# A change to a kernel

A Trainium2 kernel in raw Bass. Each change is traced through the code before it is run; then its result is given, and at the end why.

## The inputs

From the reference program:

~~~python
kernel_name = 'mk_adj_resnorm_d4_adj_r2_aa1e63'
~~~

The reference program's inputs, by name, type and shape:

~~~text
x: float32 [2048, 256]
adj: float32 [2048, 2048]
L0_gnn_W: float32 [8, 256, 32]
L0_gnn_b: float32 [8, 32]
L1_gnn_W: float32 [256, 1024]
L1_gnn_a: float32 [4, 512, 1]
L2_gnn_W1: float32 [512, 256]
L2_gnn_b1: float32 [256]
L2_gnn_W2: float32 [512, 256]
L2_gnn_b2: float32 [256]
L3_gnn_W: float32 [256, 256]
~~~

## The kernel

This version passes the check below.

~~~python
import math
from contextlib import ExitStack
import concourse.bass as bass
from concourse import mybir
def graph_stack(nc, x_in, adj_in, w0_in, b0_in, w1_in, a_in, w2a_in, b1_in, w2b_in, b2_in, w3_in, out):
    F32, F16, BF16 = mybir.dt.float32, mybir.dt.float16, mybir.dt.bfloat16
    ALU, ACT, AX = mybir.AluOpType, mybir.ActivationFunctionType, mybir.AxisListType
    P = 128
    N, D = x_in.shape
    T = N // P
    H, A2 = a_in.shape[0], a_in.shape[1]
    K2 = D // P
    KI = 2 * K2 * P
    R = 4
    CH = R * P
    PAIRS = (N // CH) * (H // 2)
    STEPS = PAIRS * T
    PW = D + 2
    WS = 64.0
    LCAP = 6 * math.log(2.0)
    SLOPE = 0.01
    EPS = 1e-5
    AHEAD = 3
    NL = 16
    LW = N // (NL // 2)
    JH = T // 2
    FIRST_CASTS = 6
    ctx = ExitStack()
    with ctx:
        def sb(name, shape, dt):
            return ctx.enter_context(nc.sbuf_tensor(name, shape, dt))
        def sem(name):
            return ctx.enter_context(nc.semaphore(name))
        adj = sb("adj", [P, T, N], BF16)
        x = sb("x", [P, T, D], F32)
        arena = sb("arena", [P, 2 * T * H * PW // 2], F32)
        w0 = sb("w0", [P, 2, K2, D], F16)
        w1 = sb("w1", [P, 2, K2, H * D], F16)
        w2a = sb("w2a", [P, 2, K2, 2 * D], F16)
        w2b = sb("w2b", [P, 2, K2, 2 * D], F16)
        w3 = sb("w3", [P, 2, K2, D], F16)
        rho = sb("rho", [P, 2, 2, CH], F32)
        ring_e = sb("ring_e", [P, 2, CH], F32)
        ring_a = sb("ring_a", [P, 2, 2, CH], F32)
        ring_hl = sb("ring_hl", [P, 4, 2, 2, CH], F16)
        ident = sb("ident", [P, P], F16)
        stat = sb("stat", [P, R, 6], F32)
        mv = sb("mv", [P, R, 2], F32)
        veps = sb("veps", [P, R], F32)
        rstd = sb("rstd", [P, R], F32)
        epsv = sb("epsv", [P, 1], F32)
        held = sb("held", [P, 1], F32)
        total = sb("total", [P, R, D], F32)
        b12 = w0[:, :, :, :].rearrange("p a k f -> p (a k f)").bitcast(F32).rearrange("p (a f) -> p a f", a=2)
        bias0 = total[:, R - 1, :]
        neghalf = sb("neghalf", [P, T], F32)
        deg = sb("deg", [P, T], F32)
        degp = sb("degp", [P, T], F32)
        dis = sb("dis", [P, T], F32)
        disw = sb("disw", [P, T], F32)
        wa = sb("wa", [P, K2, 2, H], F32)
        was = sb("was", [P, 2, K2, 2, H], F16)
        dall = sb("dall", [P, T, H], F32)
        dmx = sb("dmx", [P, H], F32)
        dmb = sb("dmb", [P, H], F32)
        bias_g = sb("bias_g", [P, H], F32)
        bias_b = sb("bias_b", [P, H], F32)
        gam = sb("gam", [P, H, T], F32)
        bet = sb("bet", [P, H, T], F32)
        betw = sb("betw", [P, H, T], F32)
        bet4 = sb("bet4", [P, H, T], F32)
        rden = sb("rden", [P, 2 * R], F32)
        ps = ctx.enter_context(nc.psum_tensor("ps", [P, 8, 512], F32))
        s_dram = nc.dram_tensor("s_scratch", [H, N], F32, kind="Internal").ap()
        def part(base, words, dt, text, **kw):
            v = base[:, words[0]:words[1]]
            if dt is not F32:
                v = v.bitcast(dt)
            return v.rearrange(text, **kw) if text else v
        PSET = T * 2 * PW // 2
        pset = [part(arena, (s * PSET, (s + 1) * PSET), F16, "p (t q f) -> p t q f", t=T, q=2) for s in range(2)]
        own = part(arena, (2 * PSET, 2 * PSET + T * D), F32, "p (t f) -> p t f", t=T)
        hid = part(arena, (2 * PSET + T * D, 2 * PSET + 2 * T * D), F32, "p (t f) -> p t f", t=T)
        STAGES = 4
        SW = JH * LW
        stage = part(arena, (PSET, PSET + STAGES * SW), F32, "p (s w) -> p s w", s=STAGES)
        w1f = part(arena, (PSET + STAGES * SW, PSET + STAGES * SW + K2 * H * D), F32, "p (k h f) -> p k h f", k=K2, h=H)
        o = PSET + STAGES * SW + K2 * H * D
        w1ff = w1f.rearrange("p k h f -> p k (h f)")
        abc = part(arena, (o, o + H * A2), F32, "p (h s f) -> p h s f", h=H, s=2)
        VW = T * H * PW // 2
        val = [part(arena, (s * VW, (s + 1) * VW), F16, "p (t h f) -> p t h f", t=T, h=H) for s in range(2)]
        a_flat = ring_a[:, :, :, :].rearrange("p a b c -> p (a b c)")
        xs = part(a_flat, (0, R * D), F16, "p (s q f) -> p s q f", s=R, q=2)
        w0f = part(a_flat, (R * D, R * D + K2 * D), F32, "p (k f) -> p k f", k=K2)
        w3f = part(a_flat, (R * D + K2 * D, R * D + 2 * K2 * D), F32, "p (k f) -> p k f", k=K2)
        r_flat = rho[:, :, :, :].rearrange("p a b c -> p (a b c)")
        w2af = part(r_flat, (0, 4 * D), F32, "p (s k f) -> p k s f", s=2, k=K2)
        w2bf = part(r_flat, (4 * D, 8 * D), F32, "p (s k f) -> p k s f", s=2, k=K2)
        srow = r_flat[0:H, :]
        prod = ring_e[:, :, :].rearrange("p a (h f) -> p (a h) f", f=D)
        xt = ring_hl[:, :, :, :, :].rearrange("p a b c d -> p (a b c d)").rearrange("p (t c) -> p t c", t=T)
        tbank = [ps[:, 4 + b, 0:KI // 2].bitcast(F16) for b in range(2)]
        ld_x = [sem(f"ld_x{i}") for i in range(R)]
        ld_adj = [sem(f"ld_adj{i}") for i in range(STAGES)]
        ld_w0, ld_w3, ld_w1, ld_w2a, ld_w2b, ld_a, ld_b, ld_b12 = (sem(n) for n in (
            "ld_w0", "ld_w3", "ld_w1", "ld_w2a", "ld_w2b", "ld_a", "ld_b", "ld_b12"))
        s_cast, s_cast_act = sem("s_cast"), sem("s_cast_act")
        s_id0, s_id, s_one, s_nh = sem("s_id0"), sem("s_id"), sem("s_one"), sem("s_nh")
        s_wh, s_wl = sem("s_wh"), sem("s_wl")
        s_prod, s_wa, s_wah, s_was = sem("s_prod"), sem("s_wa"), sem("s_wah"), sem("s_was")
        s_xb = sem("s_xb")
        s_hi, s_lo = sem("s_hi"), sem("s_lo")
        s_t, s_xt = sem("s_t"), sem("s_xt")
        s_w, s_ph, s_c = sem("s_w"), sem("s_ph"), sem("s_c")
        s_acc, s_sum = sem("s_acc"), sem("s_sum")
        s_deg, s_degp, s_dis, s_disw = sem("s_deg"), sem("s_degp"), sem("s_dis"), sem("s_disw")
        s_u, s_v, s_h = sem("s_u"), sem("s_v"), sem("s_h")
        s_stat, s_aggr, s_ve, s_rstd, s_norm = (sem(n) for n in ("s_stat", "s_aggr", "s_ve", "s_rstd", "s_norm"))
        s_dmx, s_dmb, s_bias, s_gb, s_bw, s_bh, s_bl = (sem(n) for n in (
            "s_dmx", "s_dmb", "s_bias", "s_gb", "s_bw", "s_bh", "s_bl"))
        s_ht, s_yh, s_yl = sem("s_ht"), sem("s_yh"), sem("s_yl")
        s_srow = sem("s_srow")
        ld_rho = [sem(f"ld_rho{i}") for i in range(2)]
        s_rx, s_rho = sem("s_rx"), sem("s_rho")
        s_e, s_a, s_ah = sem("s_e"), sem("s_a"), sem("s_ah")
        s_al = [sem("s_al_dve"), sem("s_al_pool")]
        s_mm = sem("s_mm")
        s_z = sem("s_z")
        s_rd, s_ev = sem("s_rd"), sem("s_ev")
        s_out = sem("s_out")
        def tiles(eng, lo, hi, body):
            t = lo
            while t % R and t < hi:
                body(t, t % R)
                t += 1
            if hi - t > R:
                with eng.Fori(t // R, hi // R) as r:
                    for u in range(R):
                        body(r * R + u, u)
            else:
                for u in range(t, hi):
                    body(u, u % R)
        def pairs(eng, body, after):
            body(0, 0)
            with eng.Fori(0, PAIRS // 2 - 1) as c:
                body(c * 2 + 1, 1)
                body(c * 2 + 2, 0)
            body(PAIRS - 1, 1)
            after(PAIRS - 1)
        def cast_done(n):
            if n < FIRST_CASTS:
                return s_cast, 2 * (n + 1)
            return (s_cast, 2 * FIRST_CASTS + n - FIRST_CASTS + 2) if n % 2 == 0 else (s_cast_act, n - FIRST_CASTS + 1)
        def cast_of(n):
            src = stage[:, n % STAGES, :].rearrange("p (j w) -> p j w", j=JH)
            return adj[:, (n % 2) * JH:(n % 2 + 1) * JH, (n // 2) * LW:(n // 2 + 1) * LW], src
        at = bass.ds
        block = ctx.enter_context(nc.Block())
        @block.sync
        def _(sp):
            xr = x_in.rearrange("(t p) d -> p t d", p=P)
            for r in range(R):
                sp.dma_start(x[:, r * R:(r + 1) * R, :], xr[:, r * R:(r + 1) * R, :]).then_inc(ld_x[r], 16)
            sp.dma_start(bias0, b0_in.rearrange("(a n) -> a n", a=1).partition_broadcast(P)).then_inc(ld_b, 16)
            adj_n = adj_in.rearrange("c h p w -> (c h) p w")
            for s in range(STAGES):
                sp.dma_start(stage[:, s, :], adj_n[s]).then_inc(ld_adj[s], 16)
            sp.dma_start(w1f, w1_in.rearrange("(k p) (h f) -> p k h f", p=P, h=H)).then_inc(ld_w1, 16)
            sp.dma_start(abc.rearrange("p h s f -> p (h s f)"),
                         a_in.rearrange("h f a -> a (h f)").partition_broadcast(P)).then_inc(ld_a, 16)
            sp.dma_start(part(r_flat, (0, 4 * D), F32, "p (c f) -> p c f", c=4),
                         w2a_in.rearrange("(c p) f -> p c f", p=P)).then_inc(ld_w2a, 16)
            sp.dma_start(part(r_flat, (4 * D, 8 * D), F32, "p (c f) -> p c f", c=4),
                         w2b_in.rearrange("(c p) f -> p c f", p=P)).then_inc(ld_w2b, 16)
            sp.dma_start(w3f, w3_in.rearrange("(k p) f -> p k f", p=P)).then_inc(ld_w3, 16)
            for n in range(STAGES, NL):
                sp.wait_ge(*cast_done(n - STAGES))
                sp.dma_start(stage[:, n % STAGES, :], adj_n[n]).then_inc(ld_adj[n % STAGES], 16)
            sp.wait_ge(s_ph, 2 * T)
            sp.dma_start(s_dram, srow).then_inc(s_srow, 16)
            sp.wait_ge(s_srow, 16)
            def load_rho(chunk, b):
                for hh in range(2):
                    sp.dma_start(rho[:, b, hh, :], s_dram[2 * b + hh:2 * b + hh + 1, at(chunk * CH, CH)]
                                 .partition_broadcast(P)).then_inc(ld_rho[b], 16)
            load_rho(0, 0)
            load_rho(0, 1)
            with sp.Fori(1, N // CH) as c:
                for b in range(2):
                    sp.wait_ge(s_a, c * (2 * T) + (b - 1) * T)
                    load_rho(c, b)
            def store(t, u):
                sp.wait_ge(s_norm, t + (3 * T + 1))
                sp.dma_start(out.rearrange("(t p) d -> t p d", p=P)[at(t, 1)].rearrange("a p d -> p (a d)"),
                             x[:, at(t, 1), :].rearrange("p a d -> p (a d)")).then_inc(s_out, 16)
            tiles(sp, 0, T, store)
            sp.wait_ge(s_out, 16 * T)
        prep_w = {0: w0, 2: w2a, 3: w2b, 4: w3}
        def tile_of(buf, t):
            return buf[:, at(t, 1), :].rearrange("p a f -> p (a f)")
        @block.scalar
        def _(act):
            act.dma_start(w0f, w0_in.rearrange("(k p) h e -> p k (h e)", p=P)).then_inc(ld_w0, 16)
            act.wait_ge(ld_w0, 16)
            nc.scalar.activation(w0[:, 0, :, :], w0f, ACT.Copy, scale=WS).then_inc(s_wh, 1)
            def split_hi(k, t, u, src, ready):
                ready(act)
                if not (k == 0 and isinstance(t, int) and t < R):
                    act.wait_ge(s_t, t + (k * T - R + 1))
                nc.scalar.activation(xs[:, u, 0, :], tile_of(src, t), ACT.Copy).then_inc(s_hi, 1)
            def take_t(k, t, u):
                act.wait_ge(s_t, t + (k * T + 1))
                nc.scalar.activation(tile_of(xt, t), tbank[u % 2], ACT.Copy).then_inc(s_xt, 1)
            def take_p(k, t, u):
                act.wait_ge(s_w, t + (k * T + 1))
                b = ps[:, 6 + u % 2, :]
                if k == 1:
                    nc.scalar.activation(srow[:, at(t * P, P)], b[0:H, P:2 * P], ACT.Copy, scale=1 / WS)\
                      .then_inc(s_ph, 1)
                    return
                dst = pset[k % 2][:, at(t, 1), 0, 0:D].rearrange("p a f -> p (a f)")
                src = b[:, D:2 * D] if k in (2, 3) else b[:, 0:D]
                nc.scalar.activation(dst, src, ACT.Copy, scale=disw[:, at(t, 1)] if k == 4 else 1 / WS)\
                  .then_inc(s_ph, 1)
            def joint(k, src, ready):
                for t in range(AHEAD):
                    split_hi(k, t, t, src, lambda e: ready(e, t))
                for t in range(1 + AHEAD - 1, T + AHEAD + 1):
                    if t < T:
                        split_hi(k, t, t % R, src, lambda e: ready(e, t))
                    if t - AHEAD < T:
                        take_t(k, t - AHEAD, (t - AHEAD) % R)
                    if t - AHEAD > 0:
                        take_p(k, t - AHEAD - 1, (t - AHEAD - 1) % R)
            def lagged(k, first=0):
                def one(t, u):
                    take_t(k, t, u)
                    take_p(k, t, u)
                tiles(act, first, T, one)
            joint(0, x, lambda e, t: e.wait_ge(ld_x[t // R], 16))
            act.wait_ge(s_w, T)
            for n, bi in enumerate((b1_in, b2_in)):
                act.dma_start(b12[:, n, :], bi.rearrange("(a n) -> a n", a=1).partition_broadcast(P)).then_inc(ld_b12, 16)
            for buf, src, s in ((w2a, w2af, ld_w2a), (w2b, w2bf, ld_w2b)):
                act.wait_ge(s, 16)
                nc.scalar.activation(buf[:, 0, :, :].rearrange("p k (s f) -> p k s f", s=2), src, ACT.Copy, scale=WS)\
                  .then_inc(s_wh, 1)
            def cast_n(n):
                act.wait_ge(ld_adj[n % STAGES], (n // STAGES + 1) * 16)
                nc.scalar.activation(*cast_of(n), ACT.Copy).then_inc(s_cast_act, 2)
            act.wait_ge(s_wa, 4 * K2)
            nc.scalar.activation(was[:, 0], wa[:, :, :, :], ACT.Copy, scale=WS).then_inc(s_wah, 1)
            act.wait_ge(ld_w1, 16)
            nc.scalar.activation(w1[:, 0, :, :], w1ff, ACT.Copy, scale=WS).then_inc(s_wh, 1)
            act.wait_ge(ld_w3, 16)
            nc.scalar.activation(w3[:, 0, :, :], w3f, ACT.Copy, scale=WS).then_inc(s_wh, 1)
            cast_n(FIRST_CASTS + 1)
            for t in range(R + 1):
                take_t(1, t, t % R)
                if t == 0:
                    act.wait_ge(s_wl, 3)
                take_p(1, t, t % R)
                if t > 0:
                    cast_n(FIRST_CASTS + 1 + 2 * t)
            lagged(1, R + 1)
            act.wait_ge(s_bias, 2)
            for h in range(H):
                nc.scalar.activation(bet[:, h, :], dall[:, :, h], ACT.Exp, scale=SLOPE, bias=bias_b[:, h:h + 1])\
                  .then_inc(s_gb, 1)
            for h in range(H):
                nc.scalar.activation(gam[:, h, :], dall[:, :, h], ACT.Exp, scale=1 - SLOPE, bias=bias_g[:, h:h + 1])\
                  .then_inc(s_gb, 1)
            def rho_exp(p, b):
                chunk16 = p // 2 if isinstance(p, int) else None
                act.wait_ge(ld_rho[b], 32 * (chunk16 + 1) if chunk16 is not None else (p + (2 - b)) * 16)
                if isinstance(p, int) and p < 2:
                    pass
                for hh in range(2):
                    h = 2 * b + hh
                    ins = nc.scalar.activation(rho[:, b, hh, :], rho[:, b, hh, :], ACT.Exp, scale=-(1 - SLOPE),
                                               bias=bias_g[:, h:h + 1])
                ins.then_inc(s_rx, 1)
            act.wait_ge(s_bw, 1)
            def value_hi(t, u):
                for half in range(2):
                    act.wait_ge(s_ht, t * 2 + (half + 1))
                    for hh in range(2):
                        h = 2 * half + hh
                        ins = nc.scalar.activation(
                            val[0][:, at(t, 1), h, 0:D].rearrange("p a f -> p (a f)"),
                            ps[:, 2 * u + half, hh * D:(hh + 1) * D], ACT.Copy, scale=betw[:, h, at(t, 1)])
                    ins.then_inc(s_yh, 1)
            tiles(act, 0, T - R, value_hi)
            rho_exp(0, 0)
            def exp_adj(p, q, jt):
                chunk = (p - q) // 2 if isinstance(p, int) else None
                n = p * T + jt
                if not isinstance(n, int) or n >= 2:
                    act.wait_ge(s_a, n - 1)
                col = chunk * CH if chunk is not None else (p - q) * (CH // 2)
                nc.scalar.activation(ring_e[:, jt % 2, :], adj[:, jt, at(col, CH)], ACT.Exp).then_inc(s_e, 1)
            def att_hi(p, jt):
                act.wait_ge(s_a, p * T + (jt + 1))
                if jt > 3:
                    act.wait_ge(s_mm, p * (T - 1) + (jt - 3))
                elif isinstance(p, int) and p == 0:
                    act.wait_ge(s_ht, 2 * R * (jt + 1))
                elif jt == 3:
                    act.wait_ge(s_z, p * (2 * R))
                else:
                    act.wait_ge(s_mm, p * (T - 1) + (jt - 2))
                nc.scalar.activation(ring_hl[:, jt % 4, 0], ring_a[:, jt % 2], ACT.Copy).then_inc(s_ah, 1)
            exp_adj(0, 0, 0)
            exp_adj(0, 0, 1)
            att_hi(0, 0)
            tiles(act, T - R, T, value_hi)
            def pair(p, q):
                for jt in range(T):
                    if isinstance(p, int) and p == 0 and jt < 2:
                        continue
                    exp_adj(p, q, jt)
                    if jt > 0:
                        att_hi(p, jt - 1)
                    elif not isinstance(p, int) or p > 0:
                        att_hi(p - 1, T - 1)
                    if jt == 8 and not (isinstance(p, int) and p == PAIRS - 1):
                        rho_exp(p + 1, 1 - q)
            pairs(act, pair, lambda p: att_hi(p, T - 1))
            act.wait_ge(s_al[0], STEPS // 2)
            act.wait_ge(s_al[1], STEPS // 2)
            joint(2, x, lambda e, t: e.wait_ge(s_norm, t + (T + 1)))
            lagged(3)
            lagged(4)
        @block.tensor
        def _(pe):
            def transpose(k, t, u):
                pe.wait_ge(s_lo, t + (k * T + 1))
                if not (isinstance(t, int) and k == 0 and t < 2):
                    pe.wait_ge(s_xt, t + (k * T - 1))
                for c in range(2 * K2):
                    ins = nc.tensor.transpose(tbank[u % 2][:, c * P:(c + 1) * P],
                                              xs[:, u, c // K2, (c % K2) * P:(c % K2 + 1) * P], ident[:, :])
                ins.then_inc(s_t, 1)
            TERMS = [(0, 0), (0, 1), (1, 0)]
            def project(k, t, u):
                pe.wait_ge(s_xt, t + (k * T + 1))
                if not (isinstance(t, int) and k == 0 and t < 2):
                    pe.wait_ge(s_c, t + (k * T - 1))
                if k == 2 and isinstance(t, int) and t < 2:
                    pe.wait_ge(s_ev, 2 * R * (PAIRS - 1) + 7 + t)
                xtt = tile_of(xt, t)
                bank = ps[:, 6 + u % 2, :]
                def xpart(a, kk):
                    return xtt[:, (a * K2 + kk) * P:(a * K2 + kk + 1) * P]
                steps = [(a, b, kk) for kk in range(K2) for a, b in TERMS]
                if k == 1:
                    for n, (a, b, kk) in enumerate(steps):
                        nc.tensor.matmul(bank[:, 0:H], xpart(a, kk), was[:, b, kk, 1, :],
                                         start=(n == 0), stop=(n == len(steps) - 1))
                    for n, (a, b, kk) in enumerate(steps):
                        ins = nc.tensor.matmul(bank[0:H, P:2 * P], was[:, b, kk, 0, :], xpart(a, kk),
                                               start=(n == 0), stop=(n == len(steps) - 1))
                    ins.then_inc(s_w, 1)
                    return
                w = prep_w[k]
                width = w.shape[3]
                for n, (a, b, kk) in enumerate(steps):
                    ins = nc.tensor.matmul(bank[:, 0:width], xpart(a, kk), w[:, b, kk, :],
                                           start=(n == 0), stop=(n == len(steps) - 1))
                ins.then_inc(s_w, 1)
            def agg_step(a, k, it, bank, j, done):
                width = D + 1 if a == 0 else D
                pp = pset[k % 2]
                lhs = adj[:, j, at(it * P, P)]
                nc.tensor.matmul(ps[:, bank, 0:width], lhs, pp[:, j, 0, 0:width], start=(j == 0), stop=False)
                ins = nc.tensor.matmul(ps[:, bank, 0:D], lhs, pp[:, j, 1, 0:D], start=False, stop=(j == T - 1))
                if done:
                    ins.then_inc(s_acc, 1)
            def group0(a, k, js):
                for j in js:
                    pe.wait_ge(s_c, k * T + j + 1)
                    for it in range(R):
                        if j == 0 and a > 0:
                            pe.wait_ge(s_sum, (a - 1) * T + T - R + it + 1)
                        agg_step(a, k, it, it, j, j == T - 1)
            def joint(k, a, before_agg):
                transpose(k, 0, 0)
                for t in range(T):
                    if t + 1 < T:
                        transpose(k, t + 1, (t + 1) % R)
                    project(k, t, t % R)
                    if t == T - R:
                        before_agg()
                    if t >= T - R:
                        j0 = (T // R) * (t - T + R)
                        group0(a, k, range(j0 - 1 if j0 else 0, j0 + R - 1))
                group0(a, k, [T - 1])
            def rest(a, knext, ready):
                k = (0, 2, 3, 4)[a]
                def one(t, u):
                    ready(t, u)
                    pe.wait_ge(s_sum, t + (a * T - R + 1))
                    for j in range(T):
                        if j == 4 and knext is not None and not (isinstance(t, int) and t == R):
                            project(knext, t - R - 1, (u - 1) % R)
                        agg_step(a, k, t, u, j, j == T - 1)
                    if knext is not None:
                        transpose(knext, t - R, u)
                one(R, 0)
                tiles(pe, R + 1, T, one)
            def tail(k, a):
                e = T - R
                plan = [([0, 1, 2], e, e - 1), ([3, 4], e + 1, e), ([5, 6], e + 2, e + 1),
                        ([7, 8], e + 3, e + 2), ([9, 10], None, e + 3), (list(range(11, T)), None, None)]
                for js, tt, tp in plan:
                    group0(a, k, js)
                    if tt is not None:
                        transpose(k, tt, tt % R)
                    if tp is not None:
                        project(k, tp, tp % R)
            pe.wait_ge(s_id, 1)
            pe.wait_ge(s_wl, 1)
            joint(0, 0, lambda: (pe.wait_ge(*cast_done(2 * R * P // LW - 1)), pe.wait_ge(s_one, 1)))
            def cast_ready(t, u):
                pe.wait_ge(s_cast, t + (FIRST_CASTS + 2 - u % 2))
                if not isinstance(t, int) or t >= FIRST_CASTS:
                    pe.wait_ge(s_cast_act, t + (2 - FIRST_CASTS - u % 2))
                if isinstance(t, int) and t == R + 1:
                    pe.wait_ge(s_was, 1)
            rest(0, 1, cast_ready)
            def values_half(t, u, half):
                xtt = tile_of(xt, t)
                if not (isinstance(t, int) and t < R):
                    pe.wait_ge(s_yl, t * 2 + (half + 1 - 2 * R))
                steps = [(a, b, kk) for kk in range(K2) for a, b in TERMS]
                for n, (a, b, kk) in enumerate(steps):
                    ins = nc.tensor.matmul(ps[:, 2 * u + half, :], xtt[:, (a * K2 + kk) * P:(a * K2 + kk + 1) * P],
                                           w1[:, b, kk, half * 512:(half + 1) * 512],
                                           start=(n == 0), stop=(n == len(steps) - 1))
                ins.then_inc(s_ht, 1)
            def values(t, u):
                for half in range(2):
                    values_half(t, u, half)
            pe.wait_ge(s_wl, 5)
            transpose(1, T - R, 0)
            project(1, T - R - 1, R - 1)
            for n in range(R):
                pe.wait_ge(s_sum, T - R + n + 1)
                values_half(n // 2, n // 2, n % 2)
                project(1, T - R + n, n)
                if n < R - 1:
                    transpose(1, T - R + n + 1, n + 1)
            pe.wait_ge(s_xt, 2 * T)
            values(2, 2)
            pe.wait_ge(s_c, 2 * T)
            values(3, 3)
            tiles(pe, R, T, values)
            pe.wait_ge(s_bl, 1)
            def pair(p, q):
                first = isinstance(p, int) and p == 0
                for jt in range(T):
                    pe.wait_ge(s_al[jt % 2], p * (T // 2) + (jt // 2 + 1))
                    for b in range(2 * R):
                        hh, it = b // R, b % R
                        if jt == 0 and first:
                            pe.wait_ge(s_yl, 2 * T - 2 * R + b + 1)
                        if jt == 0 and not first:
                            pe.wait_ge(s_ev, p * (2 * R) + (b + 1 - 2 * R))
                        h = 2 * q + hh
                        hi = ring_hl[:, jt % 4, 0, hh, it * P:(it + 1) * P]
                        lo = ring_hl[:, jt % 4, 1, hh, it * P:(it + 1) * P]
                        acc = ps[:, b, 0:D + 1]
                        nc.tensor.matmul(acc, hi, val[0][:, jt, h, 0:D + 1], start=(jt == 0), stop=False)
                        nc.tensor.matmul(acc, hi, val[1][:, jt, h, 0:D + 1], start=False, stop=False)
                        ins = nc.tensor.matmul(acc, lo, val[0][:, jt, h, 0:D + 1], start=False, stop=(jt == T - 1))
                        if jt == T - 1:
                            ins.then_inc(s_z, 1)
                    if jt < T - 1:
                        ins.then_inc(s_mm, 1)
            pairs(pe, pair, lambda p: None)
            pe.wait_ge(s_ev, 2 * R * (PAIRS - 1) + 6)
            joint(2, 1, lambda: None)
            rest(1, 3, lambda t, u: None)
            tail(3, 2)
            rest(2, 4, lambda t, u: None)
            tail(4, 3)
            rest(3, None, lambda t, u: None)
        @block.vector
        def _(dve):
            dve.wait_ge(s_wh, 1)
            nc.vector.scalar_tensor_tensor(w0[:, 1, :, :], w0f, WS, w0[:, 0, :, :], op0=ALU.mult, op1=ALU.subtract)\
              .then_inc(s_wl, 1)
            def cast_n(n):
                dve.wait_ge(ld_adj[n % STAGES], (n // STAGES + 1) * 16)
                nc.vector.tensor_copy(*cast_of(n)).then_inc(s_cast, 2)
            def split_lo(k, t, u, src):
                dve.wait_ge(s_hi, t + (k * T + 1))
                nc.vector.tensor_sub(xs[:, u, 1, :], tile_of(src, t), xs[:, u, 0, :]).then_inc(s_lo, 1)
            def take(k, t, u):
                dve.wait_ge(s_ph, t + (k * T + 1))
                b = ps[:, 6 + u % 2, :]
                if k == 1:
                    nc.vector.tensor_scalar(tile_of(dall, t), b[:, 0:H], 1 / WS, None, ALU.mult).then_inc(s_c, 1)
                    return
                hi = pset[k % 2][:, at(t, 1), 0, 0:D].rearrange("p a f -> p (a f)")
                lo = pset[k % 2][:, at(t, 1), 1, 0:D].rearrange("p a f -> p (a f)")
                ot = tile_of(own, t)
                if k in (2, 3):
                    nc.vector.scalar_tensor_tensor(ot, b[:, 0:D], 1 / WS, b12[:, k - 2, :],
                                                   op0=ALU.mult, op1=ALU.add)
                if k == 4:
                    nc.vector.tensor_scalar(ot, b[:, 0:D], disw[:, at(t, 1)], None, ALU.mult)
                src = b[:, D:2 * D] if k in (2, 3) else b[:, 0:D]
                nc.vector.scalar_tensor_tensor(lo, src, disw[:, at(t, 1)] if k == 4 else 1 / WS, hi,
                                               op0=ALU.mult, op1=ALU.subtract).then_inc(s_c, 1)
            def hold(s, value):
                dve.wait_ge(s, value)
                nc.vector.memset(held[:, :], 0.0)
            def statistics(l, slot):
                nc.vector.bn_stats(stat[:, slot, :], total[:, slot, :]).then_inc(s_stat, 1)
                hold(s_stat, l + 1)
                nc.vector.bn_aggr(mv[:, slot, :], stat[:, slot, :]).then_inc(s_aggr, 1)
            def normalise(l, slot, xt_):
                dve.wait_ge(s_rstd, l + 1)
                nc.vector.tensor_scalar(xt_, total[:, slot, :], mv[:, slot, 0:1], rstd[:, slot:slot + 1],
                                        ALU.subtract, ALU.mult).then_inc(s_norm, 1)
            def stages(a, k, t, u):
                q, l = t + a * T, t + (a - 2) * T
                acc, xt_, ot, ht_, tot = ps[:, u, 0:D], tile_of(x, t), tile_of(own, t), tile_of(hid, t), total[:, u, :]
                def first():
                    if a == 0 and isinstance(t, int) and t == 0:
                        dve.wait_ge(s_xb, T)
                    dve.wait_ge(s_acc, q + 1)
                    if a == 0:
                        nc.vector.tensor_copy(deg[:, at(t, 1)], ps[:, u, D:D + 1]).then_inc(s_deg, 1)
                        nc.vector.tensor_tensor(tot, acc, xt_, ALU.add).then_inc(s_sum, 1)
                    else:
                        nc.vector.tensor_tensor(ht_ if a == 1 else ot, acc, ot, ALU.add).then_inc(s_sum, 1)
                def relu():
                    dve.wait_ge(s_sum, q + 1)
                    if a == 1:
                        nc.vector.tensor_scalar(ht_, ht_, 0.0, None, ALU.max).then_inc(s_h, 1)
                    elif a == 2:
                        nc.vector.scalar_tensor_tensor(ot, ot, 0.0, ht_, op0=ALU.max, op1=ALU.add).then_inc(s_u, 1)
                    else:
                        nc.vector.tensor_scalar(ot, ot, dis[:, at(t, 1)], 0.0, ALU.mult, ALU.max).then_inc(s_u, 1)
                def residual():
                    dve.wait_ge(s_u, l + 1)
                    if a == 2:
                        nc.vector.scalar_tensor_tensor(tot, ot, 0.0, xt_, op0=ALU.max, op1=ALU.add).then_inc(s_v, 1)
                    else:
                        nc.vector.tensor_tensor(tot, ot, xt_, ALU.add).then_inc(s_v, 1)
                def stats():
                    if a == 0:
                        dve.wait_ge(s_sum, q + 1)
                    else:
                        dve.wait_ge(s_v, l + 1)
                    nc.vector.bn_stats(stat[:, u, :], tot).then_inc(s_stat, 1)
                def aggregate_stats():
                    hold(s_stat, q + 1)
                    nc.vector.bn_aggr(mv[:, u, :], stat[:, u, :]).then_inc(s_aggr, 1)
                out_ = [first]
                if a > 0:
                    out_.append(relu)
                if a > 1:
                    out_.append(residual)
                if a != 1:
                    out_ += [stats, aggregate_stats]
                late_ = [lambda: normalise(q, u, xt_)] if a != 1 else []
                def split():
                    dve.wait_ge(s_t, t + (k * T - R + 1))
                    if a == 1:
                        dve.wait_ge(s_h, t + 1)
                        nc.vector.tensor_scalar(xs[:, u, 0, :], ht_, 0.0, None, ALU.max).then_inc(s_hi, 1)
                    else:
                        nc.vector.tensor_scalar(xs[:, u, 0, :], tot, mv[:, u, 0:1], rstd[:, u:u + 1],
                                                ALU.subtract, ALU.mult).then_inc(s_hi, 1)
                if k is not None:
                    late_ += [split, lambda: split_lo(k, t, u, hid if a == 1 else x)]
                return out_, late_
            def first_sums(a, k):
                lines = [sum(stages(a, k, t, t), []) for t in range(R)]
                for s, st in enumerate(lines[0]):
                    st()
                    if 0 < s < R:
                        lines[s][0]()
                for line in lines[len(lines[0]):]:
                    line[0]()
                rows = len(lines[0])
                for s in range(1, rows + 1):
                    for t in (1, 2):
                        if 1 <= s - (t - 1) < rows:
                            lines[t][s - (t - 1)]()
                for st in lines[3][1:]:
                    st()
            def other_sums(a, k, fill={}):
                def one(t, u):
                    early, late_ = stages(a, k, t, u)
                    for st in early:
                        st()
                    if k is not None:
                        take(k, t - R, u)
                    if isinstance(t, int) and t in fill:
                        fill[t]()
                    for st in late_:
                        st()
                for t in fill:
                    one(t, t % R)
                tiles(dve, R + len(fill), T, one)
                if k is not None:
                    for t in range(T - R, T):
                        take(k, t, t % R)
            def sum_products(n):
                dve.wait_ge(s_prod, n + 1)
                heads = slice(2 * (n % 2), 2 * (n % 2) + 2)
                nc.vector.reduce_sum(wa[:, n // 4, n // 2 % 2, heads], prod[:, heads], axis=AX.X).then_inc(s_wa, 1)
            CASTS_AT = {5: 0, 7: 1, 9: 2, 11: 3, T - 2: 4, T - 1: 5, T: 6}
            SUMS_AT = {T - 3: (0, 1, 2, 3), T - 2: (4, 5), T - 1: (6, 7)}
            for t in range(T + AHEAD + 1):
                if t < T:
                    dve.wait_ge(ld_x[t // R], 16)
                    split_lo(0, t, t % R, x)
                if t > AHEAD:
                    take(0, t - AHEAD - 1, (t - AHEAD - 1) % R)
                if t - AHEAD in CASTS_AT:
                    cast_n(CASTS_AT[t - AHEAD])
                for n in SUMS_AT.get(t - AHEAD, ()):
                    sum_products(n)
            def weight_lo(n, buf, src, halves=range(K2)):
                dve.wait_ge(s_wh, n + 1)
                for kk in halves:
                    hi, lo = buf[:, 0, kk, :], buf[:, 1, kk, :]
                    if n in (1, 2):
                        hi, lo = (v.rearrange("p (s f) -> p s f", s=2) for v in (hi, lo))
                    ins = nc.vector.scalar_tensor_tensor(lo, src[:, kk], WS, hi, op0=ALU.mult, op1=ALU.subtract)
                if kk == K2 - 1:
                    ins.then_inc(s_wl, 1)
            def was_lo():
                dve.wait_ge(s_wah, 1)
                nc.vector.scalar_tensor_tensor(was[:, 1], wa[:, :, :, :], WS, was[:, 0],
                                               op0=ALU.mult, op1=ALU.subtract).then_inc(s_was, 1)
            fill = {0: was_lo, 1: lambda: weight_lo(2, w2b, w2bf), 2: lambda: cast_n(8), 3: lambda: cast_n(10),
                    4: lambda: weight_lo(3, w1, w1ff), 5: lambda: cast_n(12), 6: lambda: cast_n(14),
                    7: lambda: weight_lo(4, w3, w3f)}
            lines = [stages(0, 1, t, t) for t in range(R)]
            for line in lines:
                line[0][0]()
            for t, (early, late_) in enumerate(lines):
                for st in early[1:]:
                    st()
                fill[t]()
                for st in late_:
                    st()
                if t == 0:
                    weight_lo(1, w2a, w2af)
            other_sums(0, 1, {t: fill[t] for t in range(R, 2 * R)})
            dve.wait_ge(s_c, 2 * T)
            nc.vector.reduce_max(dmx[:, :], dall[:, :, :].rearrange("p t h -> p h t"), axis=AX.X).then_inc(s_dmx, 1)
            dve.wait_ge(s_dmb, 1)
            nc.vector.tensor_scalar(bias_b[:, :], dmb[:, :], -SLOPE, None, ALU.mult).then_inc(s_bias, 1)
            nc.vector.tensor_scalar(bias_g[:, :], dmb[:, :], -(1 - SLOPE), LCAP, ALU.mult, ALU.add).then_inc(s_bias, 1)
            dve.wait_ge(s_gb, H)
            nc.vector.tensor_scalar(betw[:, :, :], bet[:, :, :], 1 / WS, None, ALU.mult).then_inc(s_bw, 1)
            nc.vector.tensor_scalar(bet4[:, :, :], bet[:, :, :], float(H), None, ALU.mult).then_inc(s_bw, 1)
            dve.wait_ge(s_bw, 2)
            def value_lo(t, u):
                for half in range(2):
                    dve.wait_ge(s_yh, t * 2 + (half + 1))
                    for hh in range(2):
                        h = 2 * half + hh
                        ins = nc.vector.scalar_tensor_tensor(
                            val[1][:, at(t, 1), h, 0:D].rearrange("p a f -> p (a f)"),
                            ps[:, 2 * u + half, hh * D:(hh + 1) * D], betw[:, h, at(t, 1)],
                            val[0][:, at(t, 1), h, 0:D].rearrange("p a f -> p (a f)"),
                            op0=ALU.mult, op1=ALU.subtract)
                    ins.then_inc(s_yl, 1)
            value_lo(0, 0)
            b4 = bet4[:, :, :].rearrange("p h t -> p t h")
            nc.vector.tensor_copy(val[0][:, :, :, D], b4).then_inc(s_bh, 1)
            dve.wait_ge(s_bh, 1)
            nc.vector.tensor_tensor(val[1][:, :, :, D], b4, val[0][:, :, :, D], ALU.subtract).then_inc(s_bl, 1)
            for t in range(1, R):
                value_lo(t, t)
            tiles(dve, R, T - R, value_lo)
            dve.wait_ge(s_gb, 2 * H)
            def cap_rho(p, b):
                dve.wait_ge(s_rx, p + 1)
                nc.vector.tensor_scalar(rho[:, b], rho[:, b], math.exp(LCAP), None, ALU.min).then_inc(s_rho, 1)
            cap_rho(0, 0)
            def weights(p, q, jt):
                n = p * T + jt
                if jt == 0:
                    dve.wait_ge(s_rho, p + 1)
                dve.wait_ge(s_e, n + 1)
                if not isinstance(n, int) or n >= 2:
                    dve.wait_ge(s_ah, n - 1)
                    dve.wait_ge(s_al[jt % 2], p * (T // 2) + jt // 2)
                for hh in range(2):
                    h = 2 * q + hh
                    ins = nc.vector.scalar_tensor_tensor(
                        ring_a[:, jt % 2, hh, :], rho[:, q, hh, :], gam[:, h, jt:jt + 1], ring_e[:, jt % 2, :],
                        op0=ALU.max, op1=ALU.mult)
                ins.then_inc(s_a, 1)
            def att_lo(m, jt):
                dve.wait_ge(s_ah, m + 1)
                nc.vector.tensor_sub(ring_hl[:, jt % 4, 1], ring_a[:, jt % 2], ring_hl[:, jt % 4, 0])\
                  .then_inc(s_al[0], 1)
            weights(0, 0, 0)
            weights(0, 0, 1)
            att_lo(0, 0)
            tiles(dve, T - R, T, value_lo)
            def take_attention(p, q):
                first = (p - q) * 2
                for b in range(2 * R + 1):
                    if b < 2 * R:
                        dve.wait_ge(s_z, p * (2 * R) + (b + 1))
                        nc.vector.reciprocal(rden[:, b:b + 1], ps[:, b, D:D + 1]).then_inc(s_rd, 1)
                    if b == 0:
                        continue
                    b -= 1
                    it = b % R
                    dve.wait_ge(s_rd, p * (2 * R) + (b + 1))
                    if b >= R:
                        dve.wait_ge(s_ev, p * (2 * R) + (it + 1))
                    xt_ = tile_of(x, first + it)
                    dst = total[:, it, :] if q == 1 and b >= R else xt_
                    nc.vector.scalar_tensor_tensor(dst, ps[:, b, 0:D], rden[:, b:b + 1], xt_,
                                                   op0=ALU.mult, op1=ALU.add).then_inc(s_ev, 1)
            def chunk_statistics(p):
                first = (p - 1) * 2
                dve.wait_ge(s_ev, p * (2 * R) + 2 * R)
                for it in range(R):
                    statistics(first + (T + it), it)
            def chunk_normalise(p):
                first = (p - 1) * 2
                for it in range(R):
                    normalise(first + (T + it), it, tile_of(x, first + it))
            def pair(p, q):
                first = isinstance(p, int) and p == 0
                for jt in range(T):
                    if not (first and jt < 2):
                        weights(p, q, jt)
                        if jt % 2 == 1:
                            att_lo(p * T + (jt - 1), jt - 1)
                    if not first:
                        if jt == 2:
                            take_attention(p - 1, 1 - q)
                        if q == 0 and jt == 5:
                            chunk_statistics(p - 1)
                        if q == 0 and jt == 8:
                            chunk_normalise(p - 1)
                    if jt == 12 and not (isinstance(p, int) and p == PAIRS - 1):
                        cap_rho(p + 1, 1 - q)
            def end(p):
                for t in range(AHEAD):
                    split_lo(2, t, t, x)
                take_attention(p, 1)
            pairs(dve, pair, end)
            dve.wait_ge(ld_b12, 32)
            for t in range(AHEAD, T + AHEAD + 1):
                if t < T:
                    split_lo(2, t, t % R, x)
                if t == AHEAD:
                    chunk_statistics(PAIRS - 1)
                if t == AHEAD + 1:
                    chunk_normalise(PAIRS - 1)
                if t > AHEAD:
                    take(2, t - AHEAD - 1, (t - AHEAD - 1) % R)
            first_sums(1, 3)
            other_sums(1, 3)
            first_sums(2, 4)
            other_sums(2, 4)
            first_sums(3, None)
            other_sums(3, None)
        @block.gpsimd
        def _(pool):
            nc.gpsimd.memset(ident[:, :], 0.0).then_inc(s_id0, 1)
            nc.gpsimd.memset(pset[0][:, :, 0, D:D + 1], 1.0).then_inc(s_one, 1)
            pool.wait_ge(s_id0, 1)
            nc.gpsimd.affine_select(out=ident[:, :], in_=ident[:, :], compare_op=ALU.not_equal, fill=1.0, base=0,
                                    pattern=[[-1, P]], channel_multiplier=1).then_inc(s_id, 1)
            nc.gpsimd.memset(neghalf[:, :], -0.5).then_inc(s_nh, 1)
            nc.gpsimd.memset(epsv[:, :], EPS).then_inc(s_nh, 1)
            pool.wait_ge(s_nh, 2)
            pool.wait_ge(ld_b, 16)
            def add_b0(t, u):
                pool.wait_ge(s_lo, t + 1)
                nc.gpsimd.tensor_tensor(tile_of(x, t), tile_of(x, t), bias0, ALU.add).then_inc(s_xb, 1)
            tiles(pool, 0, T, add_b0)
            pool.wait_ge(ld_w1, 16)
            pool.wait_ge(ld_a, 16)
            for n in range(4 * K2):
                heads = slice(2 * (n % 2), 2 * (n % 2) + 2)
                if n >= 2:
                    pool.wait_ge(s_wa, n - 1)
                nc.gpsimd.tensor_tensor(prod[:, heads], w1f[:, n // 4, heads], abc[:, heads, n // 2 % 2, :], ALU.mult)\
                  .then_inc(s_prod, 1)
            def inv_std(l, slot):
                pool.wait_ge(s_aggr, l + 1)
                nc.gpsimd.tensor_tensor(veps[:, slot:slot + 1], mv[:, slot, 1:2], epsv[:, :], ALU.add).then_inc(s_ve, 1)
                pool.wait_ge(s_ve, l + 1)
                nc.gpsimd.tensor_tensor(rstd[:, slot:slot + 1], veps[:, slot:slot + 1], neghalf[:, 0:1], ALU.pow)\
                  .then_inc(s_rstd, 1)
            tiles(pool, 0, T, inv_std)
            pool.wait_ge(s_dmx, 1)
            nc.gpsimd.partition_all_reduce(dmb[:, :], dmx[:, :], P, bass.bass_isa.ReduceOp.max).then_inc(s_dmb, 1)
            pool.wait_ge(s_deg, T)
            nc.gpsimd.tensor_scalar(degp[:, :], deg[:, :], 1.0, None, ALU.add).then_inc(s_degp, 1)
            pool.wait_ge(s_degp, 1)
            nc.gpsimd.tensor_tensor(dis[:, :], degp[:, :], neghalf[:, :], ALU.pow).then_inc(s_dis, 1)
            pool.wait_ge(s_dis, 1)
            nc.gpsimd.tensor_scalar(disw[:, :], dis[:, :], 1 / WS, None, ALU.mult).then_inc(s_disw, 1)
            def att_lo(m, jt):
                pool.wait_ge(s_ah, m + 1)
                nc.gpsimd.tensor_sub(ring_hl[:, jt % 4, 1], ring_a[:, jt % 2], ring_hl[:, jt % 4, 0])\
                  .then_inc(s_al[1], 1)
            def pair(p, q):
                first = isinstance(p, int) and p == 0
                for jt in range(1, T, 2):
                    att_lo(p * T + jt, jt)
                    if jt == 5 and q == 0 and not first:
                        for it in range(R):
                            inv_std((p - 2) * 2 + (T + it), it)
            pairs(pool, pair, lambda p: [inv_std((p - 1) * 2 + (T + it), it) for it in range(R)])
            tiles(pool, 2 * T, 4 * T, inv_std)
_ORDER = ["x", "adj", "L0_gnn_W", "L0_gnn_b", "L1_gnn_W", "L1_gnn_a", "L2_gnn_W1", "L2_gnn_b1", "L2_gnn_W2",
          "L2_gnn_b2", "L3_gnn_W"]
def kernel(**inputs):
    import numpy as np
    import concourse.bacc as bacc
    from concourse import mybir as _mybir
    from concourse.bass_utils import run_bass_kernel_spmd
    host = {k: np.asarray(inputs[k]) for k in _ORDER}
    n = host["adj"].shape[0]
    blocks, halves, p = 8, 2, 128
    host["adj"] = np.ascontiguousarray(
        host["adj"].T.reshape(halves, n // (halves * p), p, blocks, n // blocks).transpose(3, 0, 2, 1, 4)
        .reshape(blocks, halves, p, -1))
    host["L0_gnn_W"] = np.ascontiguousarray(host["L0_gnn_W"].transpose(1, 0, 2))
    host["L0_gnn_b"] = host["L0_gnn_b"].reshape(-1)
    nc = bacc.Bacc("TRN2", target_bir_lowering=False, num_devices=1)
    arrays, args = {}, []
    for k in _ORDER:
        a = np.ascontiguousarray(host[k])
        arrays[f"in_{k}"] = a
        args.append(nc.dram_tensor(f"in_{k}", a.shape, _mybir.dt.from_np(a.dtype), kind="ExternalInput").ap())
    args.append(nc.dram_tensor("out_x", host["x"].shape, _mybir.dt.float32, kind="ExternalOutput").ap())
    graph_stack(nc, *args)
    r = run_bass_kernel_spmd(nc, [arrays], core_ids=[0])
    return r.results[0]["out_x"]
~~~

## The check

Each version is built for the chip and then run in the instruction-level simulator with its race detector on. The run must end, and the outputs must be finite and agree with the reference within bounds. A version can fail by a data race, a semaphore race, a deadlock, NaN or inf, wrong values, a read of memory that it has not written, or a refusal by the build. The simulator fills memory that was never written with NaN and refuses most reads of bytes that still belong to an earlier tile.

## Change 1, to the kernel above

~~~diff
--- before.py
+++ after.py
@@ -221,6 +221,8 @@
                     return
                 dst = pset[k % 2][:, at(t, 1), 0, 0:D].rearrange("p a f -> p (a f)")
                 src = b[:, D:2 * D] if k in (2, 3) else b[:, 0:D]
+                if k == 4:
+                    nc.scalar.activation(tile_of(own, t), src, ACT.Copy, scale=disw[:, at(t, 1)])
                 nc.scalar.activation(dst, src, ACT.Copy, scale=disw[:, at(t, 1)] if k == 4 else 1 / WS)\
                   .then_inc(s_ph, 1)
             def joint(k, src, ready):
@@ -509,8 +511,6 @@
                 if k in (2, 3):
                     nc.vector.scalar_tensor_tensor(ot, b[:, 0:D], 1 / WS, b12[:, k - 2, :],
                                                    op0=ALU.mult, op1=ALU.add)
-                if k == 4:
-                    nc.vector.tensor_scalar(ot, b[:, 0:D], disw[:, at(t, 1)], None, ALU.mult)
                 src = b[:, D:2 * D] if k in (2, 3) else b[:, 0:D]
                 nc.vector.scalar_tensor_tensor(lo, src, disw[:, at(t, 1)] if k == 4 else 1 / WS, hi,
                                                op0=ALU.mult, op1=ALU.subtract).then_inc(s_c, 1)
@@ -569,6 +569,7 @@
                     out_ += [stats, aggregate_stats]
                 late_ = [lambda: normalise(q, u, xt_)] if a != 1 else []
                 def split():
+                    dve.wait_ge(s_hi, t + (k * T - R + 1))
                     dve.wait_ge(s_t, t + (k * T - R + 1))
                     if a == 1:
                         dve.wait_ge(s_h, t + 1)
@@ -577,7 +578,7 @@
                         nc.vector.tensor_scalar(xs[:, u, 0, :], tot, mv[:, u, 0:1], rstd[:, u:u + 1],
                                                 ALU.subtract, ALU.mult).then_inc(s_hi, 1)
                 if k is not None:
-                    late_ += [split, lambda: split_lo(k, t, u, hid if a == 1 else x)]
+                    late_.append(split)
                 return out_, late_
             def first_sums(a, k):
                 lines = [sum(stages(a, k, t, t), []) for t in range(R)]
@@ -592,22 +593,27 @@
                     for t in (1, 2):
                         if 1 <= s - (t - 1) < rows:
                             lines[t][s - (t - 1)]()
-                for st in lines[3][1:]:
+                for n, st in enumerate(lines[3][1:]):
+                    if n + 1 == len(lines[3]) - len(stages(a, k, 3, 3)[1]) and k is not None:
+                        take(k, 0, 0)
                     st()
             def other_sums(a, k, fill={}):
                 def one(t, u):
-                    early, late_ = stages(a, k, t, u)
-                    for st in early:
-                        st()
-                    if k is not None:
-                        take(k, t - R, u)
+                    early, late_ = stages(a, k, t, u)[0], stages(a, k, t - 1, (u - 1) % R)[1]
+                    if isinstance(t, int) and t == R:
+                        late_ = []
+                    if k is not None and not (isinstance(t, int) and t == R and a > 0):
+                        late_.append(lambda: take(k, t - R, u))
                     if isinstance(t, int) and t in fill:
-                        fill[t]()
-                    for st in late_:
-                        st()
+                        late_.append(fill[t])
+                    for n in range(max(len(early), len(late_))):
+                        for st in early[n:n + 1] + late_[n:n + 1]:
+                            st()
                 for t in fill:
                     one(t, t % R)
                 tiles(dve, R + len(fill), T, one)
+                for st in stages(a, k, T - 1, R - 1)[1]:
+                    st()
                 if k is not None:
                     for t in range(T - R, T):
                         take(k, t, t % R)
@@ -802,7 +808,13 @@
                 pool.wait_ge(s_ve, l + 1)
                 nc.gpsimd.tensor_tensor(rstd[:, slot:slot + 1], veps[:, slot:slot + 1], neghalf[:, 0:1], ALU.pow)\
                   .then_inc(s_rstd, 1)
-            tiles(pool, 0, T, inv_std)
+            def prep_lo(k, t, u, src):
+                pool.wait_ge(s_hi, t + (k * T + 1))
+                nc.gpsimd.tensor_sub(xs[:, u, 1, :], tile_of(src, t), xs[:, u, 0, :]).then_inc(s_lo, 1)
+            def norm_and_lo(t, u):
+                inv_std(t, u)
+                prep_lo(1, t, u, x)
+            tiles(pool, 0, T, norm_and_lo)
             pool.wait_ge(s_dmx, 1)
             nc.gpsimd.partition_all_reduce(dmb[:, :], dmx[:, :], P, bass.bass_isa.ReduceOp.max).then_inc(s_dmb, 1)
             pool.wait_ge(s_deg, T)
@@ -823,7 +835,12 @@
                         for it in range(R):
                             inv_std((p - 2) * 2 + (T + it), it)
             pairs(pool, pair, lambda p: [inv_std((p - 1) * 2 + (T + it), it) for it in range(R)])
-            tiles(pool, 2 * T, 4 * T, inv_std)
+            tiles(pool, 0, T, lambda t, u: prep_lo(3, t, u, hid))
+            def norm_and_last_lo(t, u):
+                inv_std(t + 2 * T, u)
+                prep_lo(4, t, u, x)
+            tiles(pool, 0, T, norm_and_last_lo)
+            tiles(pool, 3 * T, 4 * T, inv_std)
 _ORDER = ["x", "adj", "L0_gnn_W", "L0_gnn_b", "L1_gnn_W", "L1_gnn_a", "L2_gnn_W1", "L2_gnn_b1", "L2_gnn_W2",
           "L2_gnn_b2", "L3_gnn_W"]
 def kernel(**inputs):
~~~

### Trace

1. The diff, in order.
   - `take_p`, k=4: ACT gains an `activation` into `own[t]`, reading PSUM bank 6 + u%2. `take` loses the DVE write of `own` for k=4.
   - `split` gains a wait on `s_hi`. `late_` loses `split_lo`.
   - `first_sums` calls `take(k, 0, 0)` inside the tail of line 3.
   - `other_sums.one` runs early stages of t with late stages of t-1, skips pieces when `isinstance(t, int) and t == R`, and adds late(T-1) after the loop.
   - Pool gains `prep_lo` for k=1, 3, 4, touching `xs[:, u, 1]`, `x`, `hid`, `s_hi` and `s_lo`. Its `inv_std` loops are regrouped.

2. Sizes: the host's `blocks, halves, p = 8, 2, 128` and the PE groups (`range(11, T)`, `(T // R) * (t - T + R)`) fit T=16, R=4. Then N=2048, D=256, H=4 and PAIRS=8 are consistent with the 512-wide head halves.

3. The ACT write to `own[t]` for k=4. Is it after the a=2 reads of `own[t]`? ACT waits `s_w >= t+65`. That comes from project(4,t), behind transpose(4,t), behind `s_lo`, behind split(4,t). DVE issues that split after residual, which read `ot`, and the stats wait on `s_v`. Ordered. The reader `first` of a=3 follows, on DVE, every take of k=4, and each take waits `s_ph`. The second activation carries `s_ph` and follows on ACT; the Trainium skill calls ACT strict FIFO. Both operands are legal: PSUM in, fp32 SBUF out, with a [P,1] scale. Closed.

4. `s_lo` now has two incrementing engines: DVE for k=0 and 2, Pool for k=1, 3, 4. Can a wait be met by the wrong one? Pool's 17th increment follows `pool.wait_ge(s_hi, t + (k * T + 1))` with value 17, set by DVE after its sixteen k=0 `split_lo`s. The k=2 increments follow the whole attention phase. Each handover is ordered. Closed.

5. Pool's write of `xs[:, u, 1]` follows `s_hi` of split(t), which itself waited `s_t` for the transposes of t-R. `x[t]` is written by normalise ahead of split on DVE, and `hid` by relu, for which split waits through `s_h`. Closed.

6. Pool blocking: `norm_and_lo` holds inv_std(t+1) until split(t). In phase a=0 DVE runs normalise(t), split(t) before normalise(t+1). In `first_sums(2, 4)` line 0 finishes before line 1's normalise, and at s=6 line 1's split precedes line 2's normalise. No cycle.

7. `other_sums(0, 1, fill)`: t=4..7 are Python ints from `for t in fill`.
   - At t=4 `late_ = []`, correct, since the preceding loop ran the late stages of 0..3. `take(1, 0)` is kept because a=0. It needs project(1,0), in PE's t=5 step, which needs `s_sum >= 2` and casts already made.
   - t=5 runs late(4): split(4) waits `s_t >= 17`, transpose(1,0), which PE issues at the end of t=4.
   - The Fori covers 8..15, with late(7)..late(14); late(15) follows. Each once. Closed.

8. `other_sums(1, 3)` has `fill={}`, so `for t in fill` runs nothing, and the call is `tiles(dve, 4, 16, one)`. Is t=4 an int there? In `tiles`, `t % R` is 0, so the while loop is skipped. `hi - t > R` is 12 > 4, so `with eng.Fori(t // R, hi // R) as r` emits `Fori(1, 4)` and `body(r * R + u, u)`. The body's t is a loop expression, never an int. Both guards `isinstance(t, int) and t == R` are therefore false. PE's `rest` peels this trip with `one(R, 0)`; DVE has no such peel.

9. The first trip, r=1, u=0, t=4, with a=1, k=3, therefore takes `late_ = stages(1, 3, 3, 3)[1]`, which is [split(3)], and appends `take(3, 0, 0)`. Were those already done? `first_sums(1, 3)`: lines[3] is [first, relu, split], length 3, one late stage. In `lines[3][1:]`, n=1 satisfies n+1 == 3-1, so take(3,0,0) runs, and then split(3). Both run a second time at t=4.

10. First copies: can take(3,0,0) there block? Project(3,0) sits in PE's t=5 step, which needs `s_sum >= 18`, from first(1,1), already issued; transpose(3,0) needs Pool's prep_lo after split(0), also issued. It completes, so the second copies are reached.

11. The trip's order is first(4), split(3) again, relu(4), take(3,0) again. The second split(3) waits `s_hi >= 48`, `s_t >= 48` and `s_h >= 4`, all met before, and writes `xs[:, 3, 0, :]`. The first split(3) raised `s_hi` to 52, releasing Pool's prep_lo(3,3), which reads `xs[:, 3, 0, :]`, and later PE's transpose(3,3), which reads the same bytes. DVE has no wait covering either: `s_t >= 48` reaches only the transposes of k=2, and first(4)'s `s_acc >= 21` comes from PE before transpose(3,0). The write is unordered with both reads.

12. The second take(3,0) reads bank 6 under `s_ph >= 49`, already met. The first take raised `s_c` to 49, exactly what project(3,2) waits for (`t + (k * T - 1)` = 49) before writing bank 6. That is a PE write and a DVE read of one bank with no order; the Trainium skill describes such a pair as a PSUM collision when simultaneous.

13. The counts also slip. `s_hi` gets an extra increment, so prep_lo(3,4), waiting for 53, may run on slot 0 before split(4). `s_c` is also one ahead, and phase a=2 duplicates normalise(3), split(3) and take(4,0) likewise. Wrong values could follow, but later than step 11.

14. `other_sums(3, None)` repeats late(3), a normalise of the same tile, for the same reason, adding one to `s_norm`. That is later still.

15. Ranking: the repeated split(3) in the first Fori trip of a=1 comes first, and its write to `xs[:, 3, 0]` is unordered against Pool and PE reads on every schedule. The repeated take with bank 6 follows directly. Wrong values and drifting counts come after. The forecast is a data race reported by the detector.

Verdict before the run: it fails with a data race (chance of passing: 3 in 100).

### Result

The version failed with a data race.

~~~text
RaceCondition: Single-core race (core 0)
WRITE(ring_a) without proper synchronization with prior op WRITE(ring_a) which is DVE instruction #842, but this WRITE is only synchronized with DVE instructions through #839.
Prior Instruction I-10128 : DVE TensorScalarPtr wait:S[s_h]>=4 out=[dt.float16@ring_a_set+1536:[[4096, 128], [1, 256]]] in=[dt.float32@arena_set+13120:[[16512, 128], [1, 256]], 0] op0=AluOpType.max reverse0=False op1=AluOpType.bypass reverse1=False apply_transpose=False is_tensor_scalar_addr=False is_scalar_tensor_tensor=False is_tensor_tensor_scan=False negate_second_output=False  update:S[s_hi]++1
Current Instruction I-10159 : DVE TensorScalarPtr out=[dt.float16@ring_a_set+1536:[[4096, 128], [1, 256]]] in=[dt.float32@arena_set:R[DVE_tmp_10168][[16512, 128], [1, 256]], 0] op0=AluOpType.max reverse0=False op1=AluOpType.bypass reverse1=False apply_transpose=False is_tensor_scalar_addr=False is_scalar_tensor_tensor=False is_tensor_tensor_scan=False negate_second_output=False  update:S[s_hi]++1
~~~

## Trying a fix

Steps 8, 9 and 11: the repeated split(3). I-10128 wrote `ring_a_set+1536`, slot 3, from `hid` at 13120; I-10159 rewrites it from a register address, DVE synchronized only through #839. A repair must give trip `t == R` an integer, curing steps 12 to 14 as well.

~~~diff
--- before.py
+++ after.py
@@ -610,7 +610,7 @@
                         for st in early[n:n + 1] + late_[n:n + 1]:
                             st()
-                for t in fill:
+                for t in fill or (R,):
                     one(t, t % R)
-                tiles(dve, R + len(fill), T, one)
+                tiles(dve, R + max(len(fill), 1), T, one)
                 for st in stages(a, k, T - 1, R - 1)[1]:
                     st()
~~~

With `fill` empty, trip 4 runs as an integer, both guards hold, trips 5 to 7 unroll and the loop covers 8 to 15. Each split, normalise and take then runs once, so `s_hi`, `s_c` and `s_norm` end at their planned counts. Phase 0 is unchanged. The remaining risk is an order between Pool's `prep_lo` and the delayed late stages that the first race hid; recounting the waits shows no cycle. Chance of passing: 88 in 100.

The patched version passed the check.

The run confirms that the build is accepted and that no race, deadlock or wrong value remains in the simulator; the patched version was not run on a chip. The patch cures the fault and keeps the whole pipelining, giving up only the rolled form of trips 4 to 7 in the three calls with empty `fill`. "A repair must give" is too strong: dropping the repeated stages from `first_sums` would also end the duplication, untested.

## Why change 1 failed

The rule comes from the code: `isinstance(t, int) and t == R` is true only while `t` is a Python int, so a guard on the first trip needs that trip unrolled. Before the change the rolled `tiles` call was safe, because `one` ran both stages of the same tile and nothing had to be skipped at t=4.

The two writes carry equal values. The extra increment could do harm on a chip (not run): `s_hi` reaches 53 before `split(4)`, which lets Pool's `prep_lo(3, 4)` subtract a stale slot 0.

The trace in hindsight. Steps 8 and 9 decided it, and both hold. Recounted and holding: `s_hi` 48, 52 and 53, `s_t` 48, `s_c` 49, `s_acc` 21.

Step 4 is false in "Pool's 17th increment": it is Pool's first and the seventeenth on `s_lo`. It is false too in "follow the whole attention phase": `end` runs `split_lo(2, t)` for t=0 to 2 before the last `take_attention`. The conclusion stands. Step 5 closes too early: its order between `split(t)` and Pool's write fails from `prep_lo(3, 4)` on, because of the extra `s_hi` increment that step 13 finds. For the same reason the link of step 3 from `s_lo` back to `split(4, t)` fails; its conclusion stands, because Pool runs `inv_std(t + 2 * T, u)` before `prep_lo(4, t, u, x)`, and that waits through `s_aggr` for the stats that follow the residual.

Step 11 picked the Pool and PE reads as the unordered partners. The message names the earlier DVE write of the same bytes, so those read pairs stay unconfirmed. The result settles that the second split runs. The bank 6 pair of step 12, the drift of step 13 and the repeated normalise of step 14 were not reported; the patched version has none of them, since the peel removes their source.

To carry over. When a change software-pipelines a loop body and guards the first trip with `isinstance(t, int)`, check at every call, including the one with an empty `fill`, that this trip is unrolled in Python and not folded into the runtime loop.
